# A change to a kernel

A Trainium2 kernel in Tile. Each change is traced through the code before it is run; then its result is given, and at the end why.

## The inputs

From the reference program:

~~~python
kernel_name = 'mk_gnn_resnorm_d2_gnn_r32_e9f945'
~~~

The reference program's inputs, by name, type and shape:

~~~text
x: float32 [3125, 128]
src: int32 [100000]
dst: int32 [100000]
edge_attr_16: float32 [100000, 16]
edge_weight: float32 [100000]
node_vec1: float32 [3125, 1]
L0_gnn_w_enc: float32 [128, 128]
L0_gnn_b_enc: float32 [128]
L0_gnn_g_enc: float32 [128]
L0_gnn_be_enc: float32 [128]
L0_gnn_w_time: float32 [32, 1]
L0_gnn_b_time: float32 [32]
L0_gnn_g_time: float32 [32]
L0_gnn_be_time: float32 [32]
L0_gnn_wm: float32 [2, 160, 320]
L0_gnn_bm: float32 [2, 160]
L0_gnn_gm: float32 [2, 160]
L0_gnn_bem: float32 [2, 160]
L0_gnn_wu: float32 [2, 160, 320]
L0_gnn_bu: float32 [2, 160]
L0_gnn_gu: float32 [2, 160]
L0_gnn_beu: float32 [2, 160]
L0_gnn_wg: float32 [2, 1, 160]
L0_gnn_bg: float32 [2, 1]
L0_gnn_w_out: float32 [128, 160]
L0_gnn_b_out: float32 [128]
L1_gnn_Wl: float32 [3, 128, 128]
L1_gnn_bl: float32 [3, 128]
L1_gnn_Wr: float32 [3, 128, 128]
L1_gnn_br: float32 [3, 128]
L1_gnn_We: float32 [3, 16, 128]
L1_gnn_att_w: float32 [3, 4, 32]
L1_gnn_bias: float32 [3, 128]
L1_gnn_gamma: float32 [3, 128]
L1_gnn_beta: float32 [3, 128]
L1_gnn_Wf: float32 [128, 128]
L1_gnn_bf: float32 [128]
~~~

## The kernel

This version passes the check below. Parts that the changes do not touch are left out, as marked.

~~~python
from contextlib import ExitStack, contextmanager
import numpy as np
import concourse.bass as bass
import concourse.tile as tile
from concourse import mybir
from concourse._compat import with_exitstack
F32 = mybir.dt.float32
BF = mybir.dt.bfloat16
I32 = mybir.dt.int32
AF = mybir.ActivationFunctionType
OP = mybir.AluOpType
AX = mybir.AxisListType
ET = mybir.EngineType
ds = bass.ds
N = 3125
K = 25
KD = K + 1
P = 125
ND = KD * P
E = 100000
EP = E + 128
J = 806
JM = 798
G = 6
NG, NGM = (J + G - 1) // G, JM // G
NHG, NHM = (J + 2) // 3, JM // 3
NB = 7
H = 128
D = 160
TD = 32
NH = 4
CH = 32
W1 = H + NH
SB = 3 * D
CG = 3
T = CG * G
AH0, AH1 = 8, 4
NEG = -1.0e30
PAD = 200.0
def chunk_times(chunks):
    end = 6 * (chunks[-1][1] + 1)
    b, at, pace = [], {}, {}
# ... lines 43 to 49 stand in the diff
            if g - 1 in at:
# ... lines 51 to 57 stand in the diff
TAIL = [(NGM, NG - 1)]
TAKES = [(1, 3, 9, 11), (1, 3, 9, 11, 17, 19), (1,)]
BANKS = (2, 2, 1)
def spaced(wanted, row, gap):
    starts = []
    for w in wanted:
        s = max(w, starts[-1] + gap if starts else 0)
        while any(sum(s + h - o in TAKES[row] for o in starts) >= BANKS[row] for h in TAKES[row]):
            s += 1
        starts.append(s)
    return starts
def points(summed, row):
    wanted, n = [], 0
    for d in range(K):
        tiles = min(JM, JM * ((d + 1) / K) ** 0.5 + 3)
        while summed(n) < tiles:
            n += 1
        wanted.append(n)
        if d in (10, 18):
            wanted.append(n + 4)
    starts = spaced(wanted, row, 1 if row == 2 else 5)
    return [(s, summed(s)) for s in starts]
ADDS = sorted(chunk_times(CHUNKS)[3].values())
POINTS = [points(lambda n: min(JM, 3 * (n - 3)), r) for r in range(2)]
POINTS.append(points(lambda n: sum(t < 6 * n for t in ADDS), 2))
def point_bounds():
    a = np.full((128, 3), -1.0, np.float32)
    for r, pts in enumerate(POINTS):
        assert len(pts) <= 128
        a[128 - len(pts):, r] = [j for _, j in pts]
    return a
V0 = [("b_enc", 128), ("g_enc", 128), ("be_enc", 128),
      ("w_time", 32), ("b_time", 32), ("g_time", 32), ("be_time", 32)]
for _l in range(2):
    V0 += [(f"{n}{_l}", D) for n in ("gm", "bem", "gu", "beu")]
NVB = sum(n for _, n in V0)
for _l in range(2):
    V0 += [(f"{n}{_l}", D) for n in ("bm", "bu")]
V0 += [("bg", 2), ("b_out", 128)]
V1 = []
for _i in range(3):
    V1 += [(f"{n}{_i}", 128) for n in ("bl", "br", "att")]
V1 += [("bf", 128)]
def offsets(v):
    o, d = 0, {}
    for n, s in v:
        d[n] = (o, s)
        o += s
    return d, o
O0, NV0 = offsets(V0)
O1, NV1 = offsets(V1)
def rows_bcast(ap, parts, offset, n):
    return bass.AP(tensor=ap.tensor, offset=ap.offset + offset, ap=[[0, parts], [1, n]])
@with_exitstack
def gnn_kernel(ctx: ExitStack, tc: tile.TileContext, x, src, dst, wgt, attr, nodev, bounds,
               vec0, vec1, cols1, w_enc, wm, wu, wg, w_out, wlr, we, wf, out):
    nc = tc.nc
    V, S, PE, PO = nc.vector, nc.scalar, nc.tensor, nc.gpsimd
    cp = ctx.enter_context(tc.tile_pool(name="consts", bufs=1))
    ctx.enter_context(tc.manual_schedule())
    cur = {}
    class Scratch:
        def tile(self, *a, **k):
            return cur["pool"].tile(*a, **k)
    @contextmanager
    def scratch(name):
        with tc.tile_pool(name=name, bufs=2, reuse_waits="tile") as p:
            old, cur["pool"] = cur.get("pool"), p
            yield p
            cur["pool"] = old
    sw = Scratch()
    def psum(name):
        return tc.tile_pool(name=name, bufs=1, space=bass.MemoryType.PSUM)
    def C(name, shape, dt=F32, pool=None):
        return (pool or cp).tile(shape, dt, name=name)
    def Dr(name, shape, dt=F32):
        return tc.dram_tile(shape, dt, name=name)
    tabA = [Dr(f"tabA{i}", [ND, D]) for i in range(2)]
    tabL = [Dr(f"tabL{i}", [ND, W1]) for i in range(3)]
    attr_slot = Dr("attr_slot", [NB * 128, 2048])
    at_d = Dr("at_d", [NG, 96, G * 128], BF)
    relrow = Dr("relrow", [NB * 128, 128], BF)
# ... lines 140 to 205 left out
    wl = [C(f"wl{i}", [128, 2, W1]) for i in range(3)]
    we6 = [C(f"we6_{i}", [96, W1], BF) for i in range(3)]
    blr = [C(f"blr{i}", [128, 2, W1]) for i in range(3)]
# ... lines 209 to 219 left out
    idf = C("idf", [128, 128])
    V.tensor_scalar(idf, io, pc, None, op0=OP.is_equal)
    idb = C("idb", [128, 128], BF)
    V.tensor_copy(idb, idf)
    ones = C("ones", [128, 128])
    V.memset(ones, 1.0)
    onesb = C("onesb", [128, 1], BF)
# ... lines 227 to 230 left out
    ac1 = acc.rearrange("p k f -> p (k f)")[:, :KD * W1].rearrange("p (k f) -> p k f", f=W1)
    b3 = C("b3", [P, KD * SB], BF)
    b31v = b3.rearrange("p (k s) -> p k s", s=SB)[:, :, :3 * W1].rearrange("p k (q f) -> p k q f", q=3)
# ... lines 234 to 237 left out
    b30 = [b3, uo[:P].bitcast(BF)]
# ... lines 239 to 253 left out
    def ks(g):
        return list(range(3 * g, min(K, 3 * g + 3)))
# ... lines 256 to 260 left out
    def kreg(engine, j):
        j4 = j & ~3
        if regs.get(engine, (None, None))[0] != j4:
            b, c = divmod(j4, 128)
            regs[engine] = (j4, load_regs(engine, kt[b:b + 1, c:c + min(4, J - j4)], K - 1))
# ... lines 266 to 305 left out
    junk = C("junk", [P, 800], BF, pool=pw)
# ... lines 307 to 348 left out
    def branches(*pair):
# ... lines 350 to 352 left out
        def yes():
            with g as br:
                box.append(br)
# ... lines 356 to 361 left out
    def pre_tiles():
# ... lines 363 to 366 left out
        V.tensor_scalar(dg, idf[:K, :K], nlc, None, op0=OP.mult)
# ... lines 368 to 402 left out
        PE.transpose(pp[0:NB, 64:192], kso[:, 0], idf)
# ... lines 404 to 420 left out
    def pre_points():
# ... lines 422 to 425 left out
        PE.transpose(pp[0:3, 64:192], cnt, idf)
# ... lines 427 to 435 left out
    def pre_block(b):
# ... lines 437 to 443 left out
        relb = pw.tile([128, 128], BF, name="relb", bufs=2)
# ... lines 445 to 447 left out
        PE.transpose(pp[:, 192:320], slf, idf)
# ... lines 449 to 456 left out
        PE.transpose(pp[:, 320:448], sl_w[:, b], idf)
        S.activation(wT[:, b * 128:(b + 1) * 128], pp[:, 320:448], AF.Copy)
# ... lines 459 to 485 left out
    with psum("pe0") as ps:
        d = {}
        def e0(g):
            p = d["p", g] = ps.tile([128, 512], F32, name="tp", bufs=3)
            for i, k in enumerate(ks(g)):
                PE.transpose(p[:, i * P:(i + 1) * P], xs[:, k], idf[:P, :P])
        def e1(g):
            w = len(ks(g)) * P
            t = d["x", g] = sw.tile([128, 3 * P], F32, name="xT")
            S.activation(t[:, :w], d.pop(("p", g))[:, :w], AF.Copy)
        def e2(g):
            p = d["p", g] = ps.tile([128, 512], F32, name="ez", bufs=2)
# ... lines 498 to 523 left out
        def e7(g):
            kk = ks(g)
            p1 = ps.tile([128, 512], F32, name="tp", bufs=3)
            p2 = ps.tile([128, 512], F32, name="tp", bufs=3)
            for i, k in enumerate(kk):
                PE.transpose(p1[:, i * P:(i + 1) * P], ha[:, k, :H], idf[:P, :P])
            for i, k in enumerate(kk):
                PE.transpose(p2[:TD, i * P:(i + 1) * P], ha[:, k, H:], idf[:P, :P])
            d["h", g] = p1, p2
        def e8(g):
            a, b = 3 * P * g, min(N, 3 * P * (g + 1))
            p1, p2 = d.pop(("h", g))
            S.activation(oT[:, a:b], p1[:, :b - a], AF.Copy)
            S.activation(hT2[:TD, a:b], p2[:TD, :b - a], AF.Copy)
# ... lines 538 to 544 left out
        def e9(g):
            d["t", g] = table(g, 0, D, ps.tile([128, 512], F32, name="tb", bufs=2))
        def e10(g):
# ... lines 548 to 550 left out
            S.activation(a[:, :m], d.pop(("t", g))[:P, :m * D].rearrange("p (m f) -> p m f", f=D), AF.Copy)
            nc.sync.dma_start(tabA[0].rearrange("(k p) f -> p k f", p=P)[:, kk[0]:kk[0] + m], a[:, :m])
        def t0(g):
            p = table(g, D, D + 1, ps.tile([128, 512], F32, name="tp", bufs=3))
            d["t", g] = p[:P, :len(ks(g)) * (D + 1)].rearrange("p (m f) -> p m f", f=D + 1)
        def t1(g):
# ... lines 557 to 559 left out
            S.activation(b30v[0][:, kk[0]:kk[0] + m, 0], p[:, :, :D], AF.Copy)
            S.activation(gate[:, 0, kk[0]:kk[0] + m].unsqueeze(2), p[:, :, D:], AF.Copy)
# ... lines 562 to 566 left out
        def t3(g):
            kk = ks(g)
            m = len(kk)
            S.activation(b30v[0][:, kk[0]:kk[0] + m, 1], d["f", g][:, :m], AF.Copy)
# ... lines 571 to 593 left out
        pipe(NG3, [t0, t1, t2, t3, t4], {1: pre_points})
# ... lines 595 to 612 left out
    def tiles(g):
        return range(g * G, min(J, (g + 1) * G))
    def thirds(n):
        return range(3 * n, min(J, 3 * n + 3))
    def weights1(i):
# ... lines 618 to 626 left out
        wes = sw.tile([16, 1, W1], F32, name="wes", bufs=1)
        nc.sync.dma_start(wes[:, 0, :H], we[i])
        ext(wes, 16, 1)
        w3 = sw.tile([16, 3, W1], BF, name="w3", bufs=1)
        r = sw.tile([16, W1], F32, name="w3r", bufs=1)
# ... lines 632 to 664 left out
    def split_hops(key, d, full, view):
        def a(p, q):
            S.activation(at(view[:, :, 0], q(ET.Activation)), full(p), AF.Copy)
# ... lines 668 to 670 left out
        def c(p, q):
            S.activation(at(view[:, :, 1], q(ET.Activation)), d["r", p], AF.Copy)
# ... lines 673 to 676 left out
    def update_hops(l, ps):
# ... lines 678 to 680 left out
        def bank():
            return ps.tile([128, 512], F32, name="ms", bufs=2)
        def h0(p, q):
# ... lines 684 to 694 left out
            S.activation(hm[:, :D], at(hs, q(ET.Activation)), AF.Copy)
# ... lines 696 to 699 left out
        def h1(p, q):
            t = d["t", p] = bank()
            hm = d["h", p]
            PE.transpose(t[:, :P], hm[:, :H], idf[:P, :P])
            PE.transpose(t[:, P:2 * P], hm[:, D + TD:], idf[:P, :P])
            PE.transpose(t[:2 * TD, 2 * P:3 * P], hm[:, H:D + TD], idf[:P, :P])
        def h2(p, q):
# ... lines 707 to 709 left out
            S.activation(t1.rearrange("f s p -> f (s p)"), t[:, :2 * P], AF.Copy)
            S.activation(t2[:2 * TD], t[:2 * TD, 2 * P:3 * P], AF.Copy)
# ... lines 712 to 718 left out
        def h4(p, q):
# ... lines 720 to 724 left out
            S.activation(z, t[:P, :D], AF.Copy)
# ... lines 726 to 740 left out
        def h10(p, q):
            t = d["t", p] = bank()
            h = d["hn", p]
            PE.transpose(t[:, 0:P], h[:, :H], idf[:P, :P])
            PE.transpose(t[:TD, P:2 * P], h[:, H:], idf[:P, :P])
        def h11(p, q):
# ... lines 747 to 749 left out
            S.activation(t1, t[:, 0:P], AF.Copy)
            S.activation(t2[:TD], t[:TD, P:2 * P], AF.Copy)
            d["t", p] = t1, t2
            hn = d.pop(("hn", p))
            if l == 0:
                S.activation(at(hb, q(ET.Activation)), hn, AF.Copy)
        hops = [h0, h1, h2, h3, h4, h6, h7, h8, h9, h10, h11]
        if l == 0:
# ... lines 758 to 762 left out
            sa, sb_, sc, se = split_hops("0", d, lambda p: d["f", p], b30v[1])
            def h13(p, q):
                t = d.pop(("t", p))
                a = sw.tile([P, D], F32, name="pa")
                S.activation(a, t[:P, :D], AF.Copy)
                nc.sync.dma_start(rows_of(tabA[1], q(ET.SP)), a)
                f = d["f", p] = sw.tile([P, D], F32, name="pf", bufs=2)
                S.activation(f, t[:P, D:2 * D], AF.Copy)
                S.activation(at(gate[:, 1].unsqueeze(2), q(ET.Activation)), t[:P, 2 * D:2 * D + 1], AF.Copy)
            return hops + [h12, h13, sa, sb_, sc, se]
# ... lines 773 to 779 left out
        def g2(p, q):
# ... lines 781 to 785 left out
            S.activation(o, t[:P, :H], AF.Copy)
# ... lines 787 to 800 left out
        def g7(p, q):
            t = d["t", p] = bank()
            PE.transpose(t[:, :P], d["o", p], idf[:P, :P])
        def g8(p, q):
            o = d.pop(("o", p))
            t1 = sw.tile([128, P], F32, name="pt")
            S.activation(t1, d["t", p][:, :P], AF.Copy)
            S.activation(at(ha[:, :, :H], q(ET.Activation)), o, AF.Copy)
            d["t", p] = t1
        def g9(p, q):
            t1 = d.pop(("t", p))
            t = d["t", p] = bank()
            PE.matmul(t[:P, :2 * W1], t1, wl[0].rearrange("p s f -> p (s f)"), start=True, stop=True)
        def g10(p, q):
            f = d["f", p] = sw.tile([P, 2, W1], F32, name="pf1", bufs=3)
            V.tensor_tensor(f, d.pop(("t", p))[:P, :2 * W1].rearrange("p (s f) -> p s f", s=2), blr[0][:P], op=OP.add)
# ... lines 817 to 826 left out
    def edge_pass0(l):
# ... lines 828 to 831 left out
        ps = es.enter_context(psum(f"pe0{l}"))
        gt, rb, oh, zb, sb, sbb, sp, scp, st, hk = {}, {}, {}, {}, {}, {}, {}, {}, {}, {}
        hops = update_hops(l, ps)
# ... lines 835 to 840 left out
        def rows(g):
            n = len(tiles(g))
            rb[g] = sw.tile([128, G, 128], BF, name="rb", bufs=3)
            nc.sync.dma_start(rb[g][:, :n], bass.AP(tensor=relrow.tensor, offset=relrow.offset + g * G * 128,
                                                    ap=[[0, 128], [128, n], [1, 128]]))
        def onehot(g):
            n = len(tiles(g))
            o = sw.tile([128, G, 128], BF, name="oh", bufs=2)
            V.tensor_scalar(o[:, :n], rb.pop(g)[:, :n], pc, None, op0=OP.is_equal)
            oh[2 * g], oh[2 * g + 1] = o[:, 0:3], o[:, 3:6]
        def zmm(n):
            z = zb[n] = ps.tile([128, 3, D], F32, name="z", bufs=3)
            for i, j in enumerate(thirds(n)):
# ... lines 854 to 856 left out
                PE.matmul(z[:, i], idf, gt[n][:, i, :], start=False, stop=True)
        def strans(m, n, a, c):
            s = sp[n] = ps.tile([128, 6, 128], BF, name="sp", bufs=1)
            if m is not None:
                for i, j in enumerate(thirds(m)):
                    PE.transpose(s[:, i, :], oh[m][:, i, :], idb)
            if a is not None:
                for i in range(3 * c, min(3 * c + 3, len(tiles(a)))):
                    PE.transpose(s[:96, 3 + i - 3 * c], hk["x", a][:, i].rearrange("p a b -> p (a b)"), idb)
# ... lines 866 to 872 left out
        def scopy(n):
            m = len(thirds(n))
            sb[n] = sw.tile([128, 3, P], F32, name="S", bufs=3)
            p = sp[n]
            for i, j in enumerate(thirds(n)):
                S.activation(sb[n][:, i, :], p[:, i, :P], AF.Copy, scale=wT[:, j:j + 1])
            if l == 0:
                sbb[n] = sw.tile([128, 3, P], BF, name="Sb", bufs=3)
                S.activation(sbb[n][:, :m], p[:, :m, :P], AF.Copy)
# ... lines 882 to 891 left out
        def scatter(n):
            scp[n] = ps.tile([P, 3, D + 2], F32, name="sc", bufs=2)
            for i, j in enumerate(thirds(n)):
                o = scp[n][:, i]
                PE.matmul(o[:, :D + 1], sb[n][:, i, :], vr[n % 3][:, i, :], start=True, stop=True)
# ... lines 897 to 902 left out
        def at0(g):
            n = len(tiles(g))
            t = sw.tile([128, G, 16], F32, name="ati", bufs=3)
            nc.sync.dma_start(t[:, :n], attr_slot.rearrange("j (e f) -> e j f", f=16)[:, g * G:g * G + n])
            hk["t", g] = t
        def at_hi(g):
            n = len(tiles(g))
            t = hk["t", g]
            hk["x", g] = x6 = sw.tile([128, G, 6, 16], BF, name="x6", bufs=4)
            S.activation(x6[:, :n, 0:3, :], t[:, :n].unsqueeze(2).to_broadcast([128, n, 3, 16]), AF.Copy)
        def at_r(g):
            n = len(tiles(g))
            hk["r", g] = r = sw.tile([128, G, 16], F32, name="atr", bufs=3)
            V.tensor_tensor(r[:, :n], hk.pop(("t", g))[:, :n], hk["x", g][:, :n, 0, :], op=OP.subtract)
        def at_mid(g):
            n = len(tiles(g))
            S.activation(hk["x", g][:, :n, 3:5, :],
                         hk["r", g][:, :n].unsqueeze(2).to_broadcast([128, n, 2, 16]), AF.Copy)
# ... lines 921 to 924 left out
        def at_out(n, g, c):
# ... lines 926 to 928 left out
            o = sw.tile([96, 3, 128], BF, name="ato")
            S.activation(o[:, :m], sp[n][:96, 3:3 + m], AF.Copy)
# ... lines 931 to 935 left out
        if l == 0:
# ... lines 937 to 954 left out
            for u in range(2 * NB):
                extra.setdefault(NHM - AH + u // 2, []).append(lambda u=u: pre_attr(u))
# ... lines 957 to 967 left out
        def steps(lo, hi, main):
# ... lines 969 to 974 left out
            for n in range(lo, hi + (max(3, 2 * (NG + 4) - hi) if main and l else 3)):
# ... lines 976 to 1004 left out
                if has(n) or a is not None:
                    strans(n if has(n) else None, n, a, c)
# ... lines 1007 to 1010 left out
                sp.pop(n, None)
                for f in extra.get(n, []) if main else []:
# ... lines 1013 to 1020 left out
        regs.clear()
# ... lines 1022 to 1030 left out
    negs = C("negs", [1, 2 * NH * (T + 1)], pool=l1)
    V.memset(negs, NEG)
    vr1 = [C(f"vs{q}", [128, G, W1], pool=l1) for q in range(3)]
    def edge_pass1(li):
        AH = AH1
        with scratch(f"ew1{li}"), psum(f"pe1{li}") as ps:
            gt, rb, oh, eat, zb, sb, sp, scp, rl = {}, {}, {}, {}, {}, {}, {}, {}, {}
            AL, DM, ch = {}, {}, {}
            def gather(g):
                gt[g] = sw.tile([128, G, W1], F32, name="gt1", bufs=AH + 8)
# ... lines 1041 to 1043 left out
            def rows(g):
                n = len(tiles(g))
                rb[g] = sw.tile([128, G, 128], BF, name="rb1", bufs=AH)
                nc.sync.dma_start(rb[g][:, :n], bass.AP(tensor=relrow.tensor, offset=relrow.offset + g * G * 128,
                                                        ap=[[0, 128], [128, n], [1, 128]]))
                eat[g] = sw.tile([96, G * 128], BF, name="at1", bufs=AH + 1)
                nc.sync.dma_start(eat[g][:, :n * 128], at_d[g, :, :n * 128])
            def onehot(g):
                n = len(tiles(g))
                oh[g] = sw.tile([128, G, 128], BF, name="oh1", bufs=9)
                V.tensor_scalar(oh[g][:, :n], rb.pop(g)[:, :n], pc, None, op0=OP.is_equal)
            def zmm(g, i):
                if i == 0:
                    zb[g] = []
                if i % 3 == 0:
                    zb[g].append(ps.tile([128, 3, W1], F32, name="z", bufs=3))
                z = zb[g][-1][:, i % 3, :]
                k = kreg(ET.PE, g * G + i)
                for q in range(3):
                    PE.matmul(z, oh[g][:P, i, :], b3[:, ds(k * SB + q * W1, W1)], start=(q == 0), stop=False)
                PE.matmul(z, eat[g][:, i * 128:(i + 1) * 128], we6[li], start=False, stop=False)
                PE.matmul(z, idf, gt[g][:, i, :], start=False, stop=True)
            def score(g, b):
                c, s = part[g]
                n = len(tiles(g))
                if b == 0:
                    if s == 0:
                        AL[c] = sw.tile([128, NH * T], F32, name="AL", bufs=3)
                    rl[g] = sw.tile([128, G, H], F32, name="rl")
# ... lines 1073 to 1078 left out
                a = heads(AL[c], c)[:, :, s * G + 3 * b:s * G + 3 * b + m]
                S.activation(a, zz[:, :m, H:].rearrange("p t h -> p h t"), AF.Copy)
            def score_sum(g):
# ... lines 1082 to 1084 left out
                q = sw.tile([128, NH, G], F32, name="rs")
                V.tensor_reduce(q[:, :, :n].rearrange("p h t -> p t h"),
                                r[:, :n].rearrange("p t (h c) -> p t h c", c=CH), axis=AX.X, op=OP.add)
                a = heads(AL[c], c)[:, :, s * G:s * G + n]
                V.tensor_tensor(a, a, q[:, :, :n], op=OP.add)
                zb.pop(g)
            def nt(c):
                g0, g1 = span[c]
                return min(J, (g1 + 1) * G) - g0 * G
            def heads(a, c):
                return a[:, :NH * nt(c)].rearrange("p (h t) -> p h t", h=NH)
            def c_load(c):
                t = nt(c)
                j0 = span[c][0] * G
                pn = sw.tile([128, 4, 128], F32, name="pn", bufs=3)
                for hd in range(NH):
# ... lines 1101 to 1104 left out
            def c_cut(c):
                t = nt(c)
                cr = ch[c]["cr"]
                pr = ch[c]["pr"] = sw.tile([1, 2, NH * (T + 1)], F32, name="pr", bufs=3)
                S.activation(pr.rearrange("p q t -> p (q t)"), negs, AF.Copy)
                S.activation(cut(pr, 0, t)[:, :, :t], cr[:, 3, :t].unsqueeze(1).to_broadcast([1, NH, t]), AF.Copy)
                S.activation(cut(pr, 1, t)[:, :, 1:], cr[:, 2, :t].unsqueeze(1).to_broadcast([1, NH, t]), AF.Copy)
            def cut(a, q, t):
                return a[:, q, :NH * (t + 1)].rearrange("p (h t) -> p h t", h=NH)
            def c0(c):
                R = NH * nt(c)
                d = ch[c]
                if c == len(CHUNKS) - 1:
                    d["mp"] = ps.tile([128, 512], F32, name="z", bufs=3)
                else:
                    d["mp"] = ps.tile([128, 512], F32, name="mc", bufs=1)
                PE.transpose(d["mp"][:R, 0:128], AL[c][:, :R], idf)
            def c1_(c):
                R = NH * nt(c)
# ... lines 1124 to 1128 left out
            def c2(c):
                R = NH * nt(c)
                d = ch[c]
                for q, col in ((0, 0), (1, 127)):
                    PE.matmul(d["mp"][0:1, 128 + 128 * q:128 + 128 * q + R], d["L"][:R, 0, col:col + 1],
                              idf[:R, :R], start=True, stop=True)
            def c3(c):
                t = nt(c)
                R = NH * t
                d = ch[c]
                d["rw"] = rw = sw.tile([1, 2, NH * (T + 1)], F32, name="rw")
                d["sc"] = sw.tile([1, 2, NH * (T + 1)], F32, name="sc_")
                S.activation(cut(rw, 0, t)[:, :, t:], negs[:, :NH].unsqueeze(2), AF.Copy)
                S.activation(cut(rw, 0, t)[:, :, :t], d["mp"][0:1, 128:128 + R].rearrange("p (h t) -> p h t", h=NH),
                             AF.Copy)
                S.activation(cut(rw, 1, t)[:, :, 1:], d["mp"][0:1, 256:256 + R].rearrange("p (h t) -> p h t", h=NH),
                             AF.Copy)
                S.activation(cut(rw, 1, t)[:, :, 0:1],
                             negs[:, :NH].unsqueeze(2) if c == 0 else ch["carry"], AF.Copy)
            def c3s(c):
                t = nt(c)
                d = ch[c]
                cr, pr, rw, sc_ = d["cr"], d["pr"], d["rw"], d["sc"]
                cc = d["cc"] = sw.tile([1, 2, NH * T], F32, name="cc")
                W = NH * (t + 1)
                V.tensor_tensor_scan(sc_[:, 0, :W][:, ::-1], pr[:, 0, :W][:, ::-1], rw[:, 0, :W][:, ::-1], NEG,
                                     OP.add, OP.max)
                V.tensor_tensor_scan(sc_[:, 1, :W], pr[:, 1, :W], rw[:, 1, :W], NEG, OP.add, OP.max)
                V.tensor_tensor(heads(cc[:, 0], c), cut(sc_, 0, t)[:, :, 1:],
                                cr[:, 1, 1:t + 1].unsqueeze(1).to_broadcast([1, NH, t]), op=OP.add)
                V.tensor_tensor(heads(cc[:, 1], c), cut(sc_, 1, t)[:, :, :t],
                                cr[:, 1, :t].unsqueeze(1).to_broadcast([1, NH, t]), op=OP.add)
                ch["carry"] = cut(sc_, 1, t)[:, :, t:]
            def c4(c):
                R = NH * nt(c)
                d = ch[c]
                for q in range(2):
                    PE.matmul(d["mp"][:R, 384 + q:385 + q], d["cc"][:, q, :R], ones[0:1, 0:1], start=True, stop=True)
            def c5(c):
                R = NH * nt(c)
                d = ch[c]
                cs = sw.tile([128, 2], F32, name="ccs")
                S.activation(cs[:R], d["mp"][:R, 384:386], AF.Copy)
                L = d["L"]
                V.scalar_tensor_tensor(L[:R, 1], d["pn"][:R, 2], cs[:R, 1:2], L[:R, 0], op0=OP.add, op1=OP.max)
                V.scalar_tensor_tensor(L[:R, 0], d["pn"][:R, 3], cs[:R, 0:1], L[:R, 1], op0=OP.add, op1=OP.max)
            def c6(c):
                R = NH * nt(c)
                d = ch[c]
                PE.transpose(d["mp"][:, 0:R], d["L"][:R, 0], idf[:R, :R])
            def c7(c):
                t = nt(c)
                d = ch[c]
                DM[c] = sw.tile([128, NH * T], F32, name="DM", bufs=3)
                m = heads(d["mp"], c)
                V.tensor_tensor(heads(DM[c], c), heads(AL.pop(c), c), m, op=OP.subtract)
                f = d["f"] = sw.tile([1, NH], F32, name="ff1", bufs=4)
                V.tensor_tensor(f.unsqueeze(2), cut(d["rw"], 1, t)[:, :, 0:1], m[0:1, :, 0:1], op=OP.subtract)
                V.tensor_scalar(f, f, 0.0, None, op0=OP.min)
                S.activation(f, f, AF.Exp)
                V.tensor_scalar(f, f, -1.0, d["cr"][:, 0, 0:1], op0=OP.add, op1=OP.mult)
            def c9(c):
                g0 = span[c][0]
                PE.matmul(sct(g0)[:, 3 * W1:3 * W1 + NH], sb[g0][0:1, 0, :], ch[c]["f"], start=True, stop=True)
            def c10(c):
                g0 = span[c][0]
                ch.pop(c)
                k = kreg(ET.DVE, g0 * G)
                f = scp[g0][0][:, 3 * W1:3 * W1 + NH]
                a = ac1[:, ds(k, 1), :H].rearrange("p k (h c) -> p (k h) c", c=CH)
                V.scalar_tensor_tensor(a, f.unsqueeze(2).to_broadcast([P, NH, CH]), 1.0, a, op0=OP.add, op1=OP.mult)
                a = ac1[:, ds(k, 1), H:]
                V.scalar_tensor_tensor(a, f.unsqueeze(1), 1.0, a, op0=OP.add, op1=OP.mult)
            def prob(g):
                c, s = part[g]
                n = len(tiles(g))
                v = vr1[g % 3]
                S.activation(v[:, :n, H:].rearrange("p t h -> p h t"), heads(DM[c], c)[:, :, s * G:s * G + n], AF.Exp)
            def weigh(g):
                n = len(tiles(g))
                v = vr1[g % 3]
                (PO if g >= NGM - 6 and g % 2 else V).tensor_tensor(
                    v[:, :n, :H].rearrange("p t (h c) -> p t h c", c=CH),
                    gt.pop(g)[:, :n, :H].rearrange("p t (h c) -> p t h c", c=CH),
# ... lines 1213 to 1226 stand in the diff
                if i == 3 or (i == 0 and g not in scp):
                    sct(g)
                PE.matmul(scp[g][-1][:, i % 3 * W1:(i % 3 + 1) * W1], sb[g][:, i, :], vr1[g % 3][:, i, :],
                          start=True, stop=True)
# ... lines 1231 to 1237 stand in the diff
                ac = at(ac1, k)
                V.tensor_scalar(rd, ac[:, H:], 1e-16, None, op0=OP.add)
                V.reciprocal(rd, rd)
                o_[p] = sw.tile([P, NH, CH], F32, name="o1")
# ... lines 1242 to 1251 stand in the diff
                k = q(ET.DVE)
                V.bn_stats(at(bst, k), at(oT.rearrange("f (k p) -> f k p", p=P), k))
            hops = [p0, p1, p2, p3]
            pts = Points(2, hops, [s for s, _ in POINTS[2]], tile_of(2))
            part = {g: (c, g - g0) for c, (g0, g1) in enumerate(CHUNKS + TAIL) for g in range(g0, g1 + 1)}
            span = CHUNKS + TAIL
            def stream(chunks, main):
                ev = []
                def emit(t, order, f, *a):
                    ev.append((t, order, len(ev), f, a))
                lo, hi = chunks[0][0], chunks[-1][1] + 1
                b, weights, scat, adds = chunk_times(chunks)
                for q, cg in enumerate(chunks):
                    c = span.index(cg)
                    emit(6 * cg[0], 1, c_load, c)
                    emit(b[q][0] - 6, 1, c_cut, c)
                    for f, t in zip((c0, c1_, c2, c3, c3s, c4, c5, c6, c7), b[q]):
                        emit(t, 2, f, c)
                    emit(scat[cg[0], 0], 2, c9, c)
                    emit(adds[cg[0], 0], 2, c10, c)
                for g in range(lo, hi):
                    if g >= lo + AH:
                        emit(6 * (g - AH), 0, gather, g)
                        emit(6 * (g - AH), 0, rows, g)
                    if g > lo:
                        emit(6 * (g - 1), 0, onehot, g)
                    emit(weights[g], 5, prob, g)
                    emit(weights[g], 5, strans, g)
                    emit(weights[g] + 3, 7, weigh, g)
                    for i in range(len(tiles(g))):
# ... lines 1282 to 1290 stand in the diff
                        emit(6 * s, 0.5, pts.step, s)
                for g in range(lo, min(lo + AH, hi)):
                    gather(g)
                    rows(g)
                onehot(lo)
                for _, _, _, f, a in sorted(ev, key=lambda e: e[:3]):
                    f(*a)
                return last + 1
            pts.rest(stream(CHUNKS, True))
            left = nc.values_load(lt_i[2:3, 0:1], min_val=0, max_val=1)
            with tc.If(left == 1):
                stream(TAIL, False)
                every = Points(2, hops, [2 * k for k in range(K)], lambda engine, p: p)
                every.rest(0)
            regs.clear()
    def node_update1(i):
        with scratch(f"nw1{i}"), psum(f"pn1{i}") as ps:
            if i < 2:
                PO.memset(acc, 0.0)
            mu = sw.tile([128, 6], F32, name="mu")
            V.bn_aggr(mu[:, 0:2], bst[:, :K])
            S.activation(mu[:, 2:3], mu[:, 1:2], AF.Sqrt, bias=eps)
            V.reciprocal(mu[:, 2:3], mu[:, 2:3])
            V.tensor_tensor(mu[:, 3:4], mu[:, 2:3], c1[:, 3 * i + 1:3 * i + 2], op=OP.mult)
            V.tensor_scalar(mu[:, 4:5], mu[:, 0:1], mu[:, 3:4], -1.0, op0=OP.mult, op1=OP.mult)
            V.tensor_tensor(mu[:, 5:6], mu[:, 4:5], c1[:, 3 * i + 2:3 * i + 3], op=OP.add)
            d = {}
            def cols(g):
                return oT[:, 3 * P * g:min(N, 3 * P * (g + 1))]
            def n0(g):
                S.activation(cols(g), cols(g), AF.Identity, scale=mu[:, 3:4], bias=mu[:, 5:6])
            def n1(g):
                V.scalar_tensor_tensor(cols(g), cols(g), 0.02, cols(g), op0=OP.mult, op1=OP.max)
            if i < 2:
                def mm(g, s):
                    p = ps.tile([128, 3, W1], F32, name="tb", bufs=4)
                    for q, k in enumerate(ks(g)):
                        PE.matmul(p[:P, q], oT[:, k * P:(k + 1) * P], wl[i + 1][:, s], start=True, stop=True)
                    d["p", g] = p
                def add(g, s, name):
                    m = len(ks(g))
                    f = d["f", g] = sw.tile([P, 3, W1], F32, name=name, bufs=5)
                    V.tensor_tensor(f[:, :m], d.pop(("p", g))[:P, :m],
                                    blr[i + 1][:P, s].unsqueeze(1).to_broadcast([P, m, W1]), op=OP.add)
                def n2(g):
                    mm(g, 0)
                def n3(g):
                    kk = ks(g)
                    add(g, 0, "fl")
                    (nc.sync if g % 2 else nc.scalar).dma_start(
                        tabL[i + 1].rearrange("(k p) f -> p k f", p=P)[:, kk[0]:kk[0] + len(kk)],
                        d.pop(("f", g))[:, :len(kk)])
                def t0(g):
                    mm(g, 1)
                def t1(g):
                    add(g, 1, "fr")
                def t2(g):
                    kk = ks(g)
                    S.activation(b31v[:, kk[0]:kk[0] + len(kk), 0], d["f", g][:, :len(kk)], AF.Copy)
                def t3(g):
                    kk = ks(g)
                    f = d["f", g][:, :len(kk)]
                    V.tensor_tensor(f, f, b31v[:, kk[0]:kk[0] + len(kk), 0], op=OP.subtract)
                def t4(g):
                    kk = ks(g)
                    S.activation(b31v[:, kk[0]:kk[0] + len(kk), 1], d["f", g][:, :len(kk)], AF.Copy)
                def t5(g):
                    kk = ks(g)
                    m = len(kk)
                    V.tensor_tensor(b31v[:, kk[0]:kk[0] + m, 2], d.pop(("f", g))[:, :m],
                                    b31v[:, kk[0]:kk[0] + m, 1], op=OP.subtract)
                pipe(NG3, [n0, n1, n2, n3])
                pipe(NG3, [t0, t1, t2, t3, t4, t5])
                return
            def f2(g):
                p = d["p", g] = ps.tile([128, 512], F32, name="tb", bufs=3)
                for q, k in enumerate(ks(g)):
                    PE.matmul(p[:P, q * H:(q + 1) * H], oT[:, k * P:(k + 1) * P], wfs, start=True, stop=True)
            def f3(g):
                kk = ks(g)
# ... lines 1371 to 1396 left out
def sort_edges(tc, dst, src, wgt, attr, s_dst, s_src, s_wgt, s_attr, s_cnt, io, pc, ones, p):
    nc = tc.nc
    V, S, PE, PO = nc.vector, nc.scalar, nc.tensor, nc.gpsimd
    with tc.tile_pool(name="sort", bufs=1) as sp:
        z = sp.tile([P, 26], I32, name="sz")
        V.memset(z, 0)
        nc.sync.dma_start(s_cnt.rearrange("(p c) -> p c", p=P), z)
        low = sp.tile([P, P], F32, name="slow")
        V.tensor_scalar(low, io[:P, :P], pc[:P], None, op0=OP.is_lt)
        up = sp.tile([P, P], F32, name="sup")
        V.tensor_scalar(up, io[:P, :P], pc[:P], None, op0=OP.is_gt)
        dumpi = sp.tile([P, 1], F32, name="sdump")
        V.tensor_scalar(dumpi, pc[:P], float(N), None, op0=OP.add)
        pad = sp.tile([128, 16], I32, name="spad")
        V.memset(pad, 0)
        padf = sp.tile([128, 16], F32, name="spadf")
# ... lines 1413 to 1417 left out
        def sweep(place):
            with tc.For_i(0, E, P) as e0:
                q = "b" if place else "a"
                di = sp.tile([P, 1], I32, name="sdi" + q)
                nc.sync.dma_start(di, dst[ds(e0, P)].unsqueeze(1))
                dr = sp.tile([P, P], I32, name="sdr" + q)
                a = dst[ds(e0, P)]
                nc.sync.dma_start(dr, a.unsqueeze(0).to_broadcast([P, P]))
                df = sp.tile([P, 1], F32, name="sdf" + q)
                V.tensor_copy(df, di)
                eq = sp.tile([P, P], F32, name="seq" + q)
                rk = sp.tile([P, 6], F32, name="srk" + q)
                V.tensor_scalar(eq, dr, df, 0.0, op0=OP.is_equal, op1=OP.add, accum_out=rk[:, 0:1])
                V.scalar_tensor_tensor(eq, eq, 1.0, low, op0=OP.mult, op1=OP.mult, accum_out=rk[:, 1:2])
                ci = sp.tile([P, 1], I32, name="sci" + q)
# ... lines 1433 to 1435 left out
                new = sp.tile([P, 1], I32, name="snew" + q)
# ... lines 1437 to 1439 left out
                to = sp.tile([P, 1], I32, name="sto" + q)
# ... lines 1441 to 1443 left out
                if place:
                    pos = sp.tile([P, 1], I32, name="spos")
                    V.tensor_tensor(pos, rk[:, 2:3], rk[:, 1:2], op=OP.add)
                    si = sp.tile([P, 1], I32, name="ssi")
                    nc.sync.dma_start(si, src[ds(e0, P)].unsqueeze(1))
                    wi = sp.tile([P, 1], F32, name="swi")
                    nc.sync.dma_start(wi, wgt[ds(e0, P)].unsqueeze(1))
                    ai = sp.tile([P, 16], F32, name="sai")
# ... lines 1452 to 1456 left out
        ci = sp.tile([P, K], I32, name="scnt")
        nc.sync.dma_start(ci, s_cnt[0:N].rearrange("(p c) -> p c", p=P))
        cf = sp.tile([P, K + 1], F32, name="scf")
        V.memset(cf[:, 0:1], 0.0)
        V.tensor_copy(cf[:, 1:], ci)
        cs = sp.tile([P, K + 1], F32, name="scs")
        V.tensor_tensor_scan(cs, ones[:P, :K + 1], cf, 0.0, OP.mult, OP.add)
        PE.matmul(p, up, cs[:, K:K + 1], start=True, stop=True)
        pb = sp.tile([P, 1], F32, name="spb")
        V.tensor_copy(pb, p)
        co = sp.tile([P, K], I32, name="sco")
# ... lines 1468 to 1470 left out
def layout(i):
# ... lines 1472 to 1476 left out
    for n, s in V0:
        if n in ("bg", "b_out", "w_time") or "_" in n:
            vec0.append(g(n).reshape(-1))
        else:
            vec0.append(g(n[:-1])[int(n[-1])].reshape(-1))
# ... lines 1482 to 1504 left out
~~~

## The check

Each version is built for the chip and then run in the instruction-level simulator with its race detector on. The run must end, and the outputs must be finite and agree with the reference within bounds. A version can fail by a data race, a semaphore race, a deadlock, NaN or inf, wrong values, a read of memory that it has not written, or a refusal by the build. The simulator fills memory that was never written with NaN and refuses most reads of bytes that still belong to an earlier tile. Tile gives a tile its slot at its first write; tiles of one tag take their slots in the order in which the code first writes them, while other ready work may be reordered; a deadlock over slots is found when the kernel is built.

## Change 1, to the kernel above

~~~diff
--- before.py
+++ after.py
@@ -43,7 +43,7 @@
     for g0, g1 in chunks:
         late = g1 >= chunks[-1][1] - 4
         steps = (0, 1, 2, 3, 3, 5, 6, 7, 8) if late else (0, 1, 4, 5, 6, 9, 10, 13, 14)
-        t0 = max(6 * (g1 + 1) + 3, b[-1][-1] + 1 if b and g1 < chunks[-1][1] else 0)
+        t0 = max(6 * (g1 + 1) + 4, b[-1][-1] + 1 if b and g1 < chunks[-1][1] else 0)
         b.append([t0 + t for t in steps])
         for g in range(g0, g1 + 1):
             at[g] = b[-1][-1] + 1
@@ -51,7 +51,7 @@
                 at[g] = max(at[g], at[g - 1] + (3 if pace[g - 1] == 3 else 6 if at[g - 1] + 6 < end else 7))
             pace[g] = 6 if at[g] < end else 3
     scat = {(g, i): at[g] + 6 + i * pace[g] / 6 for g in at for i in range(6)}
-    add = {(g, i): scat[g, i] + pace[g] / 2 for g, i in scat}
+    add = {(g, i): scat[g, i] + pace[g] * 2 / 3 for g, i in scat}
     assert list(add.values()) == sorted(add.values())
     return b, at, scat, add
 CHUNKS = [(g, g + CG - 1) for g in range(0, NGM - 4, CG)] + [(NGM - 4, NGM - 3), (NGM - 2,) * 2, (NGM - 1,) * 2]
@@ -1213,14 +1213,23 @@
                     v[:, :n, H:].unsqueeze(3).to_broadcast([128, n, NH, CH]), op=OP.mult)
             def strans(g):
                 n = len(tiles(g))
-                sp = ps.tile([128, G, 128], BF, name="sp", bufs=1)
+                sp = spare()
                 o = oh.pop(g)
                 for i in range(n):
-                    PE.transpose(sp[:, i, :], o[:, i, :], idb)
+                    PE.transpose(sp[0][:, i, :], o[:, i, :], idb)
+                for p in wait_:
+                    turn(p, sp)
+                wait_.clear()
                 sb[g] = sw.tile([128, G, P], F32, name="S1", bufs=3)
-                S.activation(sb[g][:, :n], sp[:, :n, :P], AF.Copy)
+                S.activation(sb[g][:, :n], sp[0][:, :n, :P], AF.Copy)
+            def spare():
+                t = ps.tile([128, 512], F32, name="sp", bufs=1)
+                return t[:, :384].bitcast(BF).rearrange("p (g e) -> p g e", g=G), t[:, 384:384 + P]
+            def turn(p, sp):
+                PE.transpose(sp[1], o_[p].rearrange("p h c -> p (h c)"), idf[:P, :P])
+                o_[p] = sp[1]
             def sct(g):
-                t = ps.tile([P, 3 * W1 + NH], F32, name="sc", bufs=2)
+                t = ps.tile([P, 3 * W1 + NH], F32, name="sc", bufs=3)
                 scp.setdefault(g, []).append(t)
                 return t
             def scatter(g, i):
@@ -1231,7 +1240,7 @@
             def add(g, i):
                 a = ac1[:, ds(kreg(ET.DVE, g * G + i), 1), :]
                 V.tensor_tensor(a, scp[g][i // 3][:, i % 3 * W1:(i % 3 + 1) * W1].unsqueeze(1), a, op=OP.add)
-            o_ = {}
+            o_, wait_ = {}, []
             def p0(p, q):
                 k = q(ET.DVE)
                 rd = sw.tile([P, NH], F32, name="rd")
@@ -1242,10 +1251,11 @@
                 V.tensor_tensor(o_[p], ac[:, :H].rearrange("p (h c) -> p h c", c=CH),
                                 rd.unsqueeze(2).to_broadcast([P, NH, CH]), op=OP.mult)
             def p1(p, q):
-                t = ps.tile([128, P], F32, name="ms", bufs=1)
-                PE.transpose(t, o_[p].rearrange("p h c -> p (h c)"), idf[:P, :P])
-                o_[p] = t
+                wait_.append(p)
             def p2(p, q):
+                if p in wait_:
+                    wait_.remove(p)
+                    turn(p, spare())
                 S.activation(at(oT.rearrange("f (k p) -> f k p", p=P), q(ET.Activation)), o_.pop(p), AF.Identity,
                              bias=c1[:, 3 * li:3 * li + 1])
             def p3(p, q):
@@ -1282,9 +1292,9 @@
                         emit(6 * g + i, 3, zmm, g, i)
                         emit(scat[g, i], 4, scatter, g, i)
                         emit(adds[g, i], 8, add, g, i)
-                    emit(6 * g + 3, 9, score, g, 0)
-                    emit(6 * g + 6, 6, score, g, 1)
-                    emit(6 * g + 6, 6, score_sum, g)
+                    emit(6 * g + 4, 6, score, g, 0)
+                    emit(6 * g + 7, 6, score, g, 1)
+                    emit(6 * g + 7, 6, score_sum, g)
                 last = int(max(adds.values())) // 6 + 1
                 if main:
                     for s in range(last + 1):
~~~

### Trace

1. The diff, in order.
 - `t0` for a chunk moves from `6*(g1+1)+3` to `+4`. This touches the times of c0..c7, and through `at` those of prob, strans, weigh and scatter.
 - `add` moves from `pace/2` to `pace*2/3` after `scat`. It also feeds `ADDS` and `POINTS[2]`.
 - `strans` now takes its PSUM tile from `spare()`: tag `sp`, [128,512] F32, bufs=1, with columns 0:384 viewed as BF [128,6,128] and 384:509 as an F32 area.
 - `turn` transposes `o_[p]` into that area and stores the view in `o_[p]`.
 - `sc` goes from 2 to 3 bufs.
 - `o_` gains `wait_`. `p1` only appends p. The `ms` tag goes away. `p2` turns p itself if nobody has.
 - score(g,0) moves from (6g+3, order 9) to (6g+4, 6). score(g,1) and score_sum move from 6g+6 to 6g+7.

2. PSUM banks in `pe1{li}`. Before: z 3, sp 1, sc 2, ms 1, mc 1 = 8. After: z 3, sp 1, sc 3, mc 1 = 8. The `sc` tile is 3*132+4 = 400 fp32 = 1600 B, one bank. The `sp` tile is 2048 B, one bank. It fits.

3. Views. 384 fp32 = 1536 B = 768 bf16 = 6*128. The second area ends at 384+125 = 509 ≤ 512. The transpose takes [125,128] with a 125x125 identity and gives [128,125], which matches `t[:, 384:384 + P]`. Does mixing bf16 and fp32 transposes in one bank hurt? The Trainium skill's PSUM page says `first_mm` clears bits, not data, and that the bytes a matmul does not write are kept. Nothing accumulates here, so the bf16 data survives. Closed.

4. Chunk times. NGM = 133, so CHUNKS are (0,2)..(126,128), (129,130), (131,131), (132,132), and `end` = 798.
 - Normal chunk k: t0 = 18k+22, last step 18k+36, at = 18k+37, 18k+43, 18k+49. The next chunk starts at 18k+55. The spacing is 6 throughout.
 - k=41: t0 = 760, at[123..125] = 775, 781, 787.
 - (126,128) is late: t0 = 778, last 786. at[126] = 793. Then 793+6 = 799 is not below 798, so at[127] = 800 with pace 3, and at[128] = 803.
 - (129,130): t0 = 790, last 798, at = 806, 809.
 - (131): t0 = max(796,799) = 799, last 807, at = 812.
 - (132): t0 = 802, last 810, at = 815.

5. The assert on sorted adds. Pace 6 gives at+10+i, pace 3 gives at+8+i/2. g=126: 803..808; g=127: 808..810.5. 808 equals 808, so the list is still sorted. g=128: 811..813.5, 129: 814..816.5, 130: 817..819.5, 131: 820..822.5, 132: 823..825.5. The assert holds.

6. `score` against `c0`. The last score_sum of a chunk is at 6*g1+7 = 6(g1+1)+1, and c0 is at 6(g1+1)+4 or later. AL is complete. z: the two tiles of g are first written at 6g and 6g+3 and read at 6g+4 and 6g+7 (order 6). The fourth tile in sequence comes at 6g+9, after the first was read at 6g+4. Three bufs suffice. The last chunk's `mp` on tag z comes at 802, after the zmm calls end at 797 and score at 799. Closed.

7. `sc` with 3 bufs. At pace 6 tiles open at at+6, +9, +12, +15, and the first is last read by the add of i=2 at at+12, before +15. At pace 3 they open at +6, +7.5, +9, +10.5 and the last read is at +9. `c9` opens the tile at `scat[g0,0]`, and `c10` at `adds[g0,0]`, order 2, goes before `add` at order 8. Closed. `mc`: t0 is at least the previous last+1, and the final chunk uses z. Closed.

8. `sp` with bufs=1 now has a second reader. The area written by `turn` inside strans is read by `p2`'s `S.activation(..., o_.pop(p), ...)`. Question: does any strans come between the strans that turned p and p2 of p? `Points.step` is left out, but `TAKES` row 2 = (1,) is the old `ms` bank taken at hop 1 of start s. So p0, p1, p2 run at steps s, s+1, s+2, emitted at 6·step, order 0.5.
 Steady part: p1 at 6m (order 0.5), strans at 6m+1, p2 at 6m+6 (order 0.5), next strans at 6m+7. Exactly one strans falls between. Closed for this part.

9. The drain. strans falls at 793, 800, 803, 806, 809, 812, 815. Steps 133, 134, 135, 136 fall at 798, 804, 810, 816. Between steps 133 and 134: 800 and 803. Between 134 and 135: 806 and 809. Between 135 and 136: 812 and 815. There are two strans in each, so a p1 at step 133, 134 or 135 puts a second strans before its p2.

10. Does a point start at 132, 133 or 134? `POINTS[2]` uses `summed(n)` = adds below 6n.
 - n=133 (t<798): groups 0..124 give 750, plus 797 → 751.
 - n=134 (t<804): 757. n=135: 766. n=136: 778. n=137: 790. n=138: 798.
 - d=21 wants 798*sqrt(0.88)+3 = 748.59+3 = 751.59. 751 is short, so n=134.
 - d=20 wants 734.4 → n=131 (739). The d=18 extra is 125+4 = 129 and d=19 becomes 130, so 131 is free and nothing pushes 134.
 - d=22 wants 768.4 → 136; d=23 wants 784.9 → 137; d=24 → 138.
 So a point starts at 134: p0 at 804, p1 at 810, p2 at 816. Had it been 133, p1 at 804 would meet 806 and 809, the same pattern.

11. What the machine does there. p1 at step 135 appends p. strans(131) at 812 allocates `sp`, transposes, runs `turn(p, sp)` and clears `wait_`. strans(132) at 815 calls `spare()` again, and its first `PE.transpose` needs the only `sp` slot. That slot is released only after all accessors of the earlier tile, including p2's ACT read, which is written at 816. On the ACT queue, strans(132)'s `S.activation(sb[g]...)` stands before p2 and waits for the PE transposes, which wait for the slot. The ScalarE queue is strict FIFO per the Trainium skill's PSUM page. `tc.manual_schedule()` is entered at the top, so the written order suggests no reordering to save it. The cycle closes. Even with reordering on other engines, p2's read stays behind strans(132)'s `S.activation` on the ACT queue.

12. Points after the stream. Start 136 has p1 at step 137 (822), after the last strans at 815, so p2 finds p in `wait_` and turns it alone. That is fine, as is `every.rest(0)` in the tail, where p1 is followed by p2 with no strans between. The fault is specific to the point started at 134.

13. Weighing. Banks, shapes, views, adds order and score timing close. The one-slot `sp` tile held over a second strans in the pace-3 drain is fixed by static times, so it is met on every build. It is a slot wait on a release whose reader comes later, and is forecast to be found as a deadlock when the kernel is built. The remaining doubt is the left-out `Points` code.

Verdict before the run: it deadlocks (chance of passing: 8 in 100).

### Result

The version deadlocked.

~~~text
DeadlockException: Deadlock detected!
Tile sp_65256 (needed by I-65257, InstMatmult from kernel.py::1219) is waiting for a slot of tag 'sp' (without tag= or offset=, a tile's tag is its name) of pool 'pe10' (bufs=1); all of that tag's slots are held by sp_65219.
If the tiles on a line above must be live at the same time, raise bufs= for their tag or give some of them another tag.
  line 1511, in kernel: with tile.TileContext(nc) as tc:
~~~

## Trying a fix

Step 11 found it: sp_65256, wanted at line 1219 in `strans`, finds the one slot of `sp` in pool `pe10` held by sp_65219, whose turned area `p2` has yet to read. A repair must stop turning once two `strans` calls fall before `p2`, from group NGM - 6 = 127.

~~~diff
--- before.py
+++ after.py
@@ -1218,7 +1218,8 @@
                 for i in range(n):
                     PE.transpose(sp[0][:, i, :], o[:, i, :], idb)
-                for p in wait_:
-                    turn(p, sp)
-                wait_.clear()
+                if g < NGM - 6:
+                    for p in wait_:
+                        turn(p, sp)
+                    wait_.clear()
                 sb[g] = sw.tile([128, G, P], F32, name="S1", bufs=3)
                 S.activation(sb[g][:, :n], sp[0][:, :n, :P], AF.Copy)
~~~

Group 126 turns at 793, is read by 798, and the next `strans` is at 800. Later points stay in `wait_`, and `p2` takes a fresh `sp` tile whose earlier readers are all written before it. `o1`, with two slots, is then held until `p2`; at starts one step apart that needs `p2` before `p0` within a step, an order the old one-slot `ms` already relied on. No space is added. The left-out `Points` code is the main doubt. Chance of passing: 85 in 100.

The patched version passed the check.

The run confirms that ending the turns at group 127 ends the deadlock; the patched version was not run on a chip. The patch cures the fault for the check. "must stop turning" from 127 is too wide: at 815 no `strans` follows, so turning was safe. The point started at 134 loses the shared tile. The old `ms` needed `p2` before the next `p1`, not "before `p0`", a guess at left-out `Points` code.

## Why change 1 failed

The deciding rule is that a tile takes its slot at its first write, as the check's text says, that the slot stays held until its readers are done, and that `tc.manual_schedule()` keeps each engine's written order, so that on ScalarE `p2`'s read cannot go ahead of the `S.activation` of the next `strans`. Before the change `ms` was a separate tag, so a point waiting for `p2` never kept `sp` from the next `strans`. That the held tile belongs to group 131 is likely, not shown.

On a chip. The build stops while the instructions are being ordered, so no program exists and nothing reaches a chip.

The trace in hindsight. The deciding steps 9, 10 and 11 hold: the `strans` times of the drain, the sum 751 against 751.59, and the slot of `sp` requested before `p2` is written. The result settles the doubt about the left-out `Points` code only as far as the tag and the kind of waiting instruction go; it names neither the group nor the point. The closed checks on banks, views, `sc`, `z` and `mc` fit the patched version, which keeps those lines and passed.

To carry over. When a transpose is moved into a one-slot PSUM tile that another stage refills, count the refills between its write and its last read at every pace of the schedule, the drain at the end included.
